# A change to a kernel

A Trainium2 kernel in raw Bass. Each change is traced through the code before it is run; then its result is given, and at the end why.

## The inputs

From the reference program:

~~~python
kernel_name = 'mk_cond_resid_d2_seqx_r8_54c99b'
~~~

The reference program's inputs, by name, type and shape:

~~~text
x: float32 [64, 32, 512]
itok_B_8_3872: int32 [64]
itok_B_2_6: int32 [64]
L0_cond_log_dt: float32 [32]
L0_cond_C: float32 [32, 64, 2]
L0_cond_log_A_real: float32 [32, 64]
L0_cond_A_imag: float32 [32, 64]
L0_cond_D: float32 [32]
L1_cond_W_gate: float32 [1376, 512]
L1_cond_W_up: float32 [1376, 512]
L1_cond_W_down: float32 [512, 1376]
L1_cond_A_gate: float32 [1, 16, 16, 512]
L1_cond_B_gate: float32 [1, 16, 1376, 16]
L1_cond_A_up: float32 [1, 16, 16, 512]
L1_cond_B_up: float32 [1, 16, 1376, 16]
L1_cond_A_down: float32 [1, 16, 16, 1376]
L1_cond_B_down: float32 [1, 16, 512, 16]
~~~

## The kernel

This version passes the check below. Parts that the changes do not touch are left out, as marked.

~~~python
from contextlib import ExitStack
import concourse.bass as bass
from concourse import mybir
F32 = mybir.dt.float32
F32R = mybir.dt.float32r
I32 = mybir.dt.int32
ALU = mybir.AluOpType
ACT = mybir.ActivationFunctionType
P = 128
NB, NH, NL = 64, 32, 512
KB = NL // P
NM = 64
NF = 1376
FB = -(-NF // P)
FLAST = NF - (FB - 1) * P
R = 16
BT = 4
NT = NB // BT
LR = BT * R
CH = [(0, 512), (512, 512), (1024, NF - 1024)]
NC = len(CH)
BLK = [(0, 4), (4, 4), (8, 3)]
WG = 2 * NF
BW = WG + NL
AW = KB * 2 * R + FB * R
DA_W = 288
DB_W = NL - DA_W
RS = 3
RC = 4
PAIRS = NH // 2
PA, PB = 32, 16
HG = 8
NG = NH // HG
LOG2E, LN2_HI = 1.4426950408889634, 0.693359375
LN2_LO = 0.6931471805599453 - LN2_HI
PI = 3.141592653589793
PI_HI = 3.140625
PI_LO = PI - PI_HI
MAGIC = 12582912.0
ABS_BITS = 0x7FFFFFFF
SCALE = 0.5
N_PRM = 6
def chunk_col(c, up):
    return 2 * CH[c][0] + up * CH[c][1]
def program(nc, xT, xr, wgu, wd, atab, btab, prm, lens, idx, out):
    top = ExitStack()
    with top:
        def sem(name):
            return top.enter_context(nc.semaphore(name))
        def sb(scope, name, shape, dt=F32):
            return scope.enter_context(nc.sbuf_tensor(name, shape, dt))
        kpad = nc.dram_tensor("kpad", (NH, P + NL), F32, kind="Internal")
# ... lines 53 to 66 left out
            small = sb(pk, "small", [P, 28, NH])
            prm_sb = sb(pk, "prm_sb", [P, N_PRM, NH])
            lvec = sb(pk, "lvec", [P, PA + PB])
# ... lines 70 to 78 left out
        with ExitStack() as pa:
            toep = sb(pa, "toep", [P, RC, 2, NL])
            um = sb(pa, "um", [P, RC, 2 * KB * NB])
            cv = sb(pa, "cv", [P, 2, 2 * KB * NB])
            len_i = sb(pa, "len_i", [P, NB], I32)
            len_f = sb(pa, "len_f", [P, NB])
            lcol = sb(pa, "lcol", [P, 2, KB])
            lmask = sb(pa, "lmask", [P, 2, KB, NB])
            stage = sb(pa, "stage", [P, RS, 2 * 512])
        b_raw.append(sb(top, "b_raw1", [LR, 2 * 512]))
# ... lines 89 to 97 left out
        t_hi = sb(top, "t_hi", [P, 2, P], F32R)
        t_lo = sb(top, "t_lo", [P, 2, P], F32R)
        td_m = sb(top, "td_m", [P, 2, LR])
        td_hi = sb(top, "td_hi", [P, P], F32R)
        td_lo = sb(top, "td_lo", [P, P], F32R)
        ht_hi = sb(top, "ht_hi", [P, FB, P], F32R)
        ht_lo = sb(top, "ht_lo", [P, FB, P], F32R)
        ps_g = [top.enter_context(nc.psum_tensor(f"ps_g{i}", [P, 512], F32)) for i in range(2)]
        ps_u = [top.enter_context(nc.psum_tensor(f"ps_u{i}", [P, 512], F32)) for i in range(2)]
        ps_da = top.enter_context(nc.psum_tensor("ps_da", [P, 512], F32))
        ps_db = top.enter_context(nc.psum_tensor("ps_db", [P, 512], F32))
        ps_x = [top.enter_context(nc.psum_tensor(f"ps_x{i}", [P, 512], F32)) for i in range(2)]
        ps_k = [ps_da, ps_db]
        ps_c = [ps_g[0], ps_g[1], ps_u[0], ps_u[1]]
        prm_in, len_in, idx_in = sem("prm_in"), sem("len_in"), sem("idx_in")
        x_in = [sem(f"x_in{g}") for g in range(NG)]
        stage_in = [sem(f"stage_in{i}") for i in range(RS)]
        stage_hi, stage_lo = sem("stage_hi"), sem("stage_lo")
        consts, ident_s, amask_ok, amask_ps, amaskt_ok = (sem("consts"), sem("ident_s"), sem("amask_ok"), sem("amask_ps"),
                                                 sem("amaskt_ok"))
        dar_ok = sem("dar_ok")
        steps = sem("steps")
        logmag, mag_done, trig_in, trig_done = sem("logmag"), sem("mag_done"), sem("trig_in"), sem("trig_done")
        ang_in, ang_out, tab_ready = sem("ang_in"), sem("ang_out"), sem("tab_ready")
        k_ps, k_ready, zero_out = sem("k_ps"), sem("k_ready"), sem("zero_out")
        k_out = [sem(f"k_out{g}") for g in range(NG)]
        toep_in = [sem(f"toep_in{i}") for i in range(RC)]
        um_in = [sem(f"um_in{i}") for i in range(RC)]
        um_ready, conv_ps, conv_sb, x1_pool = sem("um_ready"), sem("conv_ps"), sem("conv_sb"), sem("x1_pool")
        x1_dve = sem("x1_dve")
        a_in = sem("a_in")
        ag_ok = sem("ag_ok")
        b_in = [sem("b_in0"), sem("b_in1")]
        bd_in = sem("bd_in")
        b_hi, b_lo = sem("b_hi"), sem("b_lo")
        bd_hi, bd_lo = sem("bd_hi"), sem("bd_lo")
        ad_hi, ad_lo = sem("ad_hi"), sem("ad_lo")
        xt_ok, xhi_ok, xlo_ok = sem("xt_ok"), sem("xhi_ok"), sem("xlo_ok")
        a_ps, tm_ok, thi_ok, tlo_ok = sem("a_ps"), sem("tm_ok"), sem("thi_ok"), sem("tlo_ok")
        g_ps, u_ps, silu_ok, act_ok = sem("g_ps"), sem("u_ps"), sem("silu_ok"), sem("act_ok")
        ht_ps, hthi_ok, htlo_ok = sem("ht_ps"), sem("hthi_ok"), sem("htlo_ok")
        ad_ps = sem("ad_ps")
        res_ps, res_ok = sem("res_ps"), sem("res_ok")
# ... lines 141 to 143 left out
        def wait(eng, s, v):
            if not isinstance(v, int) or v > 0:
                eng.wait_ge(s, v)
        def tiles(eng, body):
            body(0, 0, True, False)
            with eng.Fori(0, NT // 2 - 1) as a:
                body(a, 1, False, False)
                body(a + 1, 0, False, False)
            body(NT // 2 - 1, 1, False, True)
        def chunk_uses(a, q, c):
            return NC * a + (NC * q + c) // 2
        pieces = []
        for c in range(NC):
            for kb in range(KB):
                cols = slice(chunk_col(c, 0), chunk_col(c, 0) + 2 * CH[c][1])
                pieces.append((wgu[kb * P:(kb + 1) * P, cols], w_hi[:, kb, cols], w_lo[:, kb, cols], P, (2 * CH[c][1],)))
        for f0 in range(0, FB - 1, 2):
            pieces.append((wd[f0 * P:(f0 + 2) * P, :].rearrange("(g p) n -> p g n", p=P),
                           wd_hi[:, f0:f0 + 2, 0:NL], wd_lo[:, f0:f0 + 2, 0:NL], P, (2, NL)))
        pieces.append((wd[(FB - 1) * P:NF, :], wd_hi[0:FLAST, FB - 1, 0:NL], wd_lo[0:FLAST, FB - 1, 0:NL], FLAST, (NL,)))
        NP_GU = KB * NC
        def staged(n):
            shape = pieces[n][4]
            size = shape[0] * (shape[1] if len(shape) > 1 else 1)
            v = stage[0:pieces[n][3], n % RS, 0:size]
            return v.rearrange("p (g n) -> p g n", g=2) if len(shape) > 1 else v
        DT, NAR, DAR, DAI = 8, 9, 10, 11
        block = top.enter_context(nc.Block())
        @block.sync
        def _(sp):
            def load_piece(n):
                wait(sp, stage_lo, n - RS + 1)
                sp.dma_start(staged(n), pieces[n][0]).then_inc(stage_in[n % RS], 16)
            def load_x(g):
                hs = slice(g * HG, (g + 1) * HG)
                w = HG * KB * NB
                sp.dma_start(x[:, hs, :, :].rearrange("p h k b -> p (h k b)"),
                             xT[:, g * w:(g + 1) * w]).then_inc(x_in[g], 16)
            def store_taps(g):
                sp.wait_ge(k_ready, g + 1)
                dst = bass.AP(tensor=kpad, offset=g * HG * (P + NL) + P, ap=[[PB, PA], [P + NL, HG], [1, PB]])
                sp.dma_start(dst, k_sb[:, g, :, :]).then_inc(k_out[g], 16)
            def load_toep(pair, slot, group, first):
                sp.wait_ge(k_out[group], 16)
                if not first:
                    sp.wait_ge(conv_ps, pair - RC + 1)
                src = bass.AP(tensor=kpad, offset=pair * (2 * (P + NL)) + 1, ap=[[1, P], [P + NL, 2], [1, NL]])
                sp.dma_start(toep[:, slot, :, :], src).then_inc(toep_in[slot], 16)
            def load_um(pair, slot, first):
                if not first:
                    sp.wait_ge(conv_ps, pair - RC + 1)
                sp.dma_start(um[:, slot, :], xr[bass.ds(pair * P, P), :]).then_inc(um_in[slot], 16)
            def indices(a, q):
                return [sp.value_load(idx_sb[0:1, bass.ds((2 * a + q) * BT + b, 1)], min_val=0, max_val=15)
                        for b in range(BT)]
            def load_a(a, q, ids):
                wait(sp, ag_ok, 2 * a + q)
                wait(sp, ad_lo, 2 * a + q)
                for b in range(BT):
                    src = atab[bass.ds(ids[b], 1), :, :].rearrange("a p n -> (a p) n")
                    sp.dma_start(a_raw[:, b, :], src).then_inc(a_in, 16)
            sp.dma_start(prm_sb[:, :, :], prm.rearrange("p (a h) -> p a h", a=N_PRM)).then_inc(prm_in, 16)
            load_piece(0)
            load_piece(1)
            sp.dma_start(len_i[:, :], lens.partition_broadcast(P)).then_inc(len_in, 16)
            sp.dma_start(idx_sb[0:1, :], idx.partition_broadcast(1)).then_inc(idx_in, 16)
            sp.wait_ge(consts, 1)
            sp.dma_start(kpad.ap()[:, 0:P], zeros[:, :]).then_inc(zero_out, 16)
            load_piece(2)
            for pair in range(RC):
                load_um(pair, pair, True)
            load_x(0)
            load_piece(3)
            load_x(1)
            load_piece(4)
            load_x(2)
            load_piece(5)
            load_piece(6)
            load_piece(7)
            sp.wait_ge(idx_in, 16)
            ids0 = indices(0, 0)
            store_taps(0)
            load_piece(8)
            sp.wait_ge(zero_out, 16)
            for pair in range(RC):
                load_toep(pair, pair, 0, True)
            store_taps(1)
            load_piece(9)
            for pair in range(RC, 2 * RC):
                load_toep(pair, pair % RC, 1, False)
                load_um(pair, pair % RC, False)
            store_taps(2)
            load_piece(10)
            for pair in range(2 * RC, PAIRS):
                load_toep(pair, pair % RC, pair // RC, False)
                load_um(pair, pair % RC, False)
                if pair == 2 * RC:
                    store_taps(3)
                if pair == 2 * RC + 2:
                    load_x(3)
            def load_b(a, q, c, ids):
                n = NC * (2 * a + q) + c
                wait(sp, b_lo, 2 * n - 2)
                slot, w = (NC * q + c) % 2, 2 * CH[c][1]
                for b in range(BT):
                    src = btab[bass.ds(ids[b], 1), :, chunk_col(c, 0):chunk_col(c, 0) + w].rearrange("a r n -> (a r) n")
                    sp.dma_start(b_raw[slot][b * R:(b + 1) * R, 0:w], src).then_inc(b_in[slot], 16)
            def load_bd(a, q, ids):
                wait(sp, bd_lo, 2 * a + q)
                for b in range(BT):
                    src = btab[bass.ds(ids[b], 1), :, WG:BW].rearrange("a r n -> (a r) n")
                    sp.dma_start(bd_raw[b * R:(b + 1) * R, :], src).then_inc(bd_in, 16)
            def store(a, q):
                t = 2 * a + q
                sp.wait_ge(y_ok, 2 * t + 2)
                sp.dma_start(out[bass.ds(t * P, P), :], y_sb[:, :]).then_inc(y_out, 16)
            load_a(0, 0, ids0)
            load_piece(11)
            load_b(0, 0, 0, ids0)
            load_piece(12)
            load_piece(13)
            sp.wait_ge(conv_ps, PAIRS - RC + 2)
            load_b(0, 0, 1, ids0)
            load_bd(0, 0, ids0)
            for n in range(14, len(pieces)):
                load_piece(n)
            def body(a, q, first, last):
                load_b(a, q, 2, indices(a, q))
                na, nq = (a, 1) if q == 0 else (a + 1, 0)
                if not last:
                    ids = indices(na, nq)
                    load_b(na, nq, 0, ids)
                if not first:
                    store(*((a, 0) if q == 1 else (a - 1, 1)))
                if not last:
                    load_a(na, nq, ids)
                    load_bd(na, nq, ids)
                    load_b(na, nq, 1, ids)
# ... lines 282 to 288 left out
        def _(pool):
            nc.gpsimd.memset(zeros[:, :], 0.0).then_inc(consts, 1)
            nc.gpsimd.iota(lvec[:, 0:PA], pattern=[[PB, PA]], base=0, channel_multiplier=0,
                           allow_small_or_imprecise_dtypes=True).then_inc(consts, 1)
            nc.gpsimd.iota(lvec[:, PA:PA + PB], pattern=[[1, PB]], base=0, channel_multiplier=0,
                           allow_small_or_imprecise_dtypes=True).then_inc(consts, 1)
            for i in range(2):
                nc.gpsimd.iota(lcol[:, i, :], pattern=[[P, KB]], base=(P - 1, 0)[i], channel_multiplier=(-1, 1)[i],
                               allow_small_or_imprecise_dtypes=True).then_inc(consts, 1)
            nc.gpsimd.memset(half_pi[:, :], PI / 2).then_inc(consts, 1)
            nc.gpsimd.memset(ident[:, :], 0.0).then_inc(ident_s, 1)
            pool.wait_ge(ident_s, 1)
# ... lines 301 to 314 left out
            def split_lo(n):
                pool.wait_ge(stage_hi, n + 1)
                nc.gpsimd.tensor_tensor(pieces[n][2], staged(n), pieces[n][1].bitcast(F32),
                                        ALU.subtract).then_inc(stage_lo, 1)
            def add_conv(pair):
                pool.wait_ge(conv_sb, pair + 1)
                v = x[:, 2 * pair:2 * pair + 2, :, :].rearrange("p h k b -> p (h k b)")
                nc.gpsimd.tensor_tensor(v, v, cv[:, pair % 2, :], ALU.add).then_inc(x1_pool, 1)
            split_lo(0)
            pool.wait_ge(consts, 6)
            pool.wait_ge(dar_ok, 1)
            for g in range(NG):
                shape = [P, HG, PA + PB]
                nc.gpsimd.tensor_tensor(gg[:, g], small[:, DAR, g * HG:(g + 1) * HG].unsqueeze(2).broadcast_to(shape),
                                        lvec[:, :].unsqueeze(1).broadcast_to(shape), ALU.mult).then_inc(logmag, 1)
            for n in range(1, 10):
                split_lo(n)
# ... lines 332 to 334 left out
            def pack_a(t):
                src = a_raw[:, :, 0:KB * 2 * R].rearrange("p b (k r) -> p k b r", r=R)
                nc.gpsimd.tensor_copy(a_gu[:, :, :, :], src).then_inc(ag_ok, 1)
            split_lo(10)
            pool.wait_ge(a_in, 16 * BT)
            pack_a(0)
            for n in range(11, len(pieces)):
                split_lo(n)
            def body(a, q, first, last):
                if not last:
                    t = 2 * a + q + 1
                    pool.wait_ge(res_ps, t)
                    pool.wait_ge(xlo_ok, t)
                    pool.wait_ge(a_ps, t)
                    pool.wait_ge(a_in, 16 * BT * (t + 1))
                    pool.wait_ge(x1_dve, PAIRS - RC)
                    nc.gpsimd.tensor_copy(xt[:, :, :].rearrange("p k (h b) -> p k h b", b=BT),
                                          x[:, :, :, bass.ds(t * BT, BT)].rearrange("p h k b -> p k h b")
                                          ).then_inc(xt_ok, 1)
                    pack_a(t)
            tiles(pool, body)
        @block.scalar
        def _(act):
            def split_hi(n):
                act.wait_ge(stage_in[n % RS], 16 * (n // RS + 1))
                nc.scalar.copy(pieces[n][1], staged(n)).then_inc(stage_hi, 1)
            def trig(g):
                s = g % 2
                act.wait_ge(trig_in, g + 1)
                if g >= 2:
                    act.wait_ge(k_ps, g - 1)
                nc.scalar.activation(e1[0:NM, s, :, :], ab[0:NM, s, :, :], ACT.Sin, bias=half_pi[0:NM, :],
                                     scale=-1.0).then_inc(trig_done, 1)
                nc.scalar.activation(e1[NM:P, s, :, :], rr[NM:P, s, :, :], ACT.Sin).then_inc(trig_done, 1)
                nc.scalar.activation(e2[0:NM, s, :, :], rr[0:NM, s, :, 0:PA], ACT.Sin).then_inc(trig_done, 1)
                nc.scalar.activation(e2[NM:P, s, :, :], ab[NM:P, s, :, 0:PA], ACT.Sin, bias=half_pi[NM:P, :],
                                     scale=-1.0).then_inc(trig_done, 1)
            split_hi(0)
            split_hi(1)
            split_hi(2)
            act.wait_ge(consts, 6)
            act.wait_ge(logmag, NG)
            nc.scalar.activation(gg[:, :, :, :], gg[:, :, :, :], ACT.Exp).then_inc(mag_done, 1)
            act.wait_ge(ang_in, 1)
            nc.scalar.activation(small[:, 16, :], small[:, 14, :], ACT.Sin).then_inc(ang_out, 1)
            nc.scalar.activation(small[:, 17, :], small[:, 15, :], ACT.Sin, bias=half_pi[:, :],
                                 scale=-1.0).then_inc(ang_out, 1)
            first_piece = [3, 8, 9, 9, NP_GU]
            for g in range(NG):
                trig(g)
                for n in range(first_piece[g], first_piece[g + 1]):
                    split_hi(n)
            act.wait_ge(k_ready, NG)
            for g in range(NG):
                act.wait_ge(k_out[g], 16)
            def x_hi_part(a, q, first):
                t = 2 * a + q
                act.wait_ge(xt_ok, t + 1)
                if first:
                    act.wait_ge(conv_ps, PAIRS)
                else:
                    wait(act, u_ps, NC * (t - 1))
                nc.scalar.copy(x_hi[:, q, :, :], xt[:, :, :]).then_inc(xhi_ok, 1)
            def b_hi_part(a, q, c, up):
                n = NC * (2 * a + q) + c
                slot, w = (NC * q + c) % 2, CH[c][1]
                if up == 0:
                    act.wait_ge(b_in[slot], 16 * BT * (chunk_uses(a, q, c) + 1))
                wait(act, u_ps if up else g_ps, n)
                nc.scalar.copy(b_spl[0:LR, up, 0:w], b_raw[slot][:, up * w:(up + 1) * w]).then_inc(b_hi, 1)
            def body(a, q, first, last):
                t = 2 * a + q
                na, nq = (a, 1) if q == 0 else (a + 1, 0)
                act.wait_ge(tm_ok, t + 1)
                wait(act, u_ps, NC * t)
                for up in range(2):
                    src = t_m[up * LR:(up + 1) * LR, :, :].rearrange("p h b -> p (h b)")
                    nc.scalar.copy(t_hi[0:LR, up, :], src).then_inc(thi_ok, 1)
                    nc.scalar.copy(t_hi[LR:P, up, :], src).then_inc(thi_ok, 1)
                if not first:
                    td_hi_part(t - 1)
                def silu(c):
                    n = NC * t + c
                    act.wait_ge(g_ps, n + 1)
                    wait(act, ht_ps, n - 1)
                    s, w = (NC * q + c) % 2, CH[c][1]
                    nc.scalar.activation(h_act[:, s, 0:w], ps_g[s][:, 0:w], ACT.Silu).then_inc(silu_ok, 1)
                def ht_hi_part(c):
                    act.wait_ge(ht_ps, NC * t + c + 1)
                    if c == 0 and first:
                        act.wait_ge(stage_lo, len(pieces))
                    elif c == 0:
                        act.wait_ge(down_ps, t)
                    evacuate(c)
                def evacuate(c):
                    f0, nf = BLK[c]
                    bank = [0, 1, 1][c]
                    if c < NC - 1:
                        nc.scalar.copy(ht_hi[:, f0:f0 + nf, :],
                                       ps_x[bank][:, 0:nf * P].rearrange("p (f t) -> p f t", t=P)).then_inc(hthi_ok, 1)
                    else:
                        nc.scalar.copy(ht_hi[:, f0:f0 + nf - 1, :],
                                       ps_x[bank][:, 0:(nf - 1) * P].rearrange("p (f t) -> p f t", t=P)).then_inc(hthi_ok, 1)
                        nc.scalar.copy(ht_hi[0:FLAST, f0 + nf - 1, :],
                                       ps_x[bank][0:FLAST, (nf - 1) * P:nf * P]).then_inc(hthi_ok, 1)
# ... lines 440 to 451 left out
                nc.scalar.copy(bd_spl[0:LR, :], bd_raw[:, :]).then_inc(bd_hi, 1)
                if first:
                    split_hi(16)
                    split_hi(17)
# ... lines 456 to 459 left out
                silu(2)
                if not last:
                    b_hi_part(na, nq, 0, 0)
                    b_hi_part(na, nq, 0, 1)
                ht_hi_part(1)
                act.wait_ge(res_ps, t + 1)
                wait(act, y_out, 16 * t)
                nc.scalar.copy(y_sb[:, :], ps_x[0][:, :]).then_inc(res_ok, 1)
                if not last:
                    x_hi_part(na, nq, False)
                ht_hi_part(2)
            def td_hi_part(t):
                act.wait_ge(td_ps, t + 1)
                wait(act, y_ps, t)
                nc.scalar.copy(td_hi[:, :], ps_x[1][:, 0:P]).then_inc(tdhi_ok, 1)
            x_hi_part(0, 0, True)
            b_hi_part(0, 0, 0, 0)
            b_hi_part(0, 0, 0, 1)
            split_hi(12)
            split_hi(13)
            tiles(act, body)
            td_hi_part(NT - 1)
        @block.vector
        def _(dve):
            count = [0]
            def step(ins, now=True):
                count[0] += 1
                ins.then_inc(steps, 1)
                if now:
                    dve.wait_ge(steps, count[0])
            def sm(i, n=1):
                return small[:, i:i + n, :]
            V = nc.vector
            def exp_parts(src, at, n):
                q_, s_, r_, k_ = sm(at, n), sm(at + n, n), sm(at + 2 * n, n), sm(at + 3 * n, n)
                step(V.tensor_scalar(r_, src, 88.0, -87.0, ALU.min, ALU.max))
                step(V.tensor_scalar(s_, r_, LOG2E, MAGIC + 127.0, ALU.mult, ALU.add))
                step(V.tensor_scalar(k_, s_, MAGIC + 127.0, None, ALU.subtract))
                step(V.tensor_scalar(s_.bitcast(I32), s_.bitcast(I32), 23, None, ALU.logical_shift_left))
                step(V.scalar_tensor_tensor(out=r_, in0=k_, scalar=-LN2_HI, in1=r_, op0=ALU.mult, op1=ALU.add))
                step(V.scalar_tensor_tensor(out=r_, in0=k_, scalar=-LN2_LO, in1=r_, op0=ALU.mult, op1=ALU.add))
                step(V.tensor_scalar(q_, r_, 1 / 5040, None, ALU.mult))
                for c in (1 / 720, 1 / 120, 1 / 24, 1 / 6, 1 / 2, 1.0):
                    step(V.scalar_tensor_tensor(out=q_, in0=q_, scalar=c, in1=r_, op0=ALU.add, op1=ALU.mult))
                return q_, s_
            def stt(o, i, i0, s, i1, op0, op1):
                step(V.scalar_tensor_tensor(out=sm(o), in0=sm(i0), scalar=s, in1=i1, op0=op0, op1=op1))
            step(V.memset(sgn[0:NM, :], 1.0), False)
            step(V.memset(sgn[NM:P, :], -1.0), False)
            prm_ = lambda i, n=1: prm_sb[:, i:i + n, :]
            dve.wait_ge(prm_in, 16)
            q_, s_ = exp_parts(prm_(0, 2), 0, 2)
            step(V.scalar_tensor_tensor(out=sm(8, 2), in0=q_, scalar=1.0, in1=s_, op0=ALU.add, op1=ALU.mult))
            V.scalar_tensor_tensor(out=sm(DAR), in0=sm(NAR), scalar=-1.0, in1=sm(DT), op0=ALU.mult,
                                   op1=ALU.mult).then_inc(dar_ok, 1)
            step(V.tensor_tensor(sm(DAI), prm_(2), sm(DT), ALU.mult))
            dve.wait_ge(consts, 6)
            step(V.tensor_scalar(sm(12), sm(DAI), 0.5, None, ALU.mult))
            step(V.tensor_scalar(sm(13), sm(12), 1 / PI, MAGIC, ALU.mult, ALU.add))
            step(V.tensor_scalar(sm(13), sm(13), MAGIC, None, ALU.subtract))
            step(V.scalar_tensor_tensor(out=sm(14), in0=sm(13), scalar=-PI_HI, in1=sm(12), op0=ALU.mult, op1=ALU.add))
            step(V.scalar_tensor_tensor(out=sm(14), in0=sm(13), scalar=-PI_LO, in1=sm(14), op0=ALU.mult, op1=ALU.add))
            V.tensor_scalar(sm(15).bitcast(I32), sm(14).bitcast(I32), ABS_BITS, None, ALU.bitwise_and).then_inc(ang_in, 1)
            def phases(g):
                s = g % 2
                hs = slice(g * HG, (g + 1) * HG)
                shape = [P, HG, PA + PB]
                lv = lvec[:, :].unsqueeze(1).broadcast_to(shape)
                dai = small[:, DAI, hs].unsqueeze(2).broadcast_to(shape)
                t_, r_, a_ = th[:, s], rr[:, s], ab[:, s]
                step(V.tensor_tensor(r_, dai, lv, ALU.mult))
                step(V.tensor_scalar(t_, r_, 1 / PI, MAGIC, ALU.mult, ALU.add))
                step(V.tensor_scalar(a_, t_, MAGIC, None, ALU.subtract))
                step(V.scalar_tensor_tensor(out=r_, in0=a_, scalar=-PI_HI, in1=r_, op0=ALU.mult, op1=ALU.add))
                step(V.scalar_tensor_tensor(out=r_, in0=a_, scalar=-PI_LO, in1=r_, op0=ALU.mult, op1=ALU.add))
                V.tensor_scalar(a_.bitcast(I32), r_.bitcast(I32), ABS_BITS, None, ALU.bitwise_and).then_inc(trig_in, 1)
            phases(0)
            dve.wait_ge(dar_ok, 1)
            q_, s_ = exp_parts(sm(DAR), 0, 1)
            step(V.tensor_tensor(sm(4), q_, s_, ALU.mult))
            step(V.scalar_tensor_tensor(out=sm(4), in0=s_, scalar=-1.0, in1=sm(4), op0=ALU.add, op1=ALU.add))
            dve.wait_ge(ang_out, 2)
            SI, CO, EM = 16, 17, 4
            step(V.tensor_tensor(sm(19), sm(SI), sm(SI), ALU.mult))
            step(V.tensor_scalar(sm(20), sm(19), -2.0, 1.0, ALU.mult, ALU.add))
            step(V.tensor_tensor(sm(20), sm(20), sm(EM), ALU.mult))
            step(V.scalar_tensor_tensor(out=sm(20), in0=sm(19), scalar=-2.0, in1=sm(20), op0=ALU.mult, op1=ALU.add))
            step(V.tensor_tensor(sm(21), sm(SI), sm(CO), ALU.mult))
            step(V.tensor_scalar(sm(21), sm(21), 2.0, None, ALU.mult))
            step(V.scalar_tensor_tensor(out=sm(21), in0=sm(EM), scalar=1.0, in1=sm(21), op0=ALU.add, op1=ALU.mult))
            XR, YI = 20, 21
            step(V.tensor_tensor(sm(22), sm(NAR), sm(NAR), ALU.mult), False)
            step(V.tensor_tensor(sm(23), prm_(2), prm_(2), ALU.mult))
            step(V.tensor_tensor(sm(22), sm(22), sm(23), ALU.add))
            step(V.reciprocal(sm(22), sm(22)))
            step(V.tensor_tensor(sm(23), sm(YI), prm_(2), ALU.mult), False)
            step(V.tensor_tensor(sm(24), sm(XR), sm(NAR), ALU.mult))
            step(V.tensor_tensor(sm(23), sm(23), sm(24), ALU.subtract))
            step(V.tensor_tensor(sm(23), sm(23), sm(22), ALU.mult), False)
            step(V.tensor_tensor(sm(24), sm(XR), prm_(2), ALU.mult), False)
            step(V.tensor_tensor(sm(25), sm(YI), sm(NAR), ALU.mult))
            step(V.scalar_tensor_tensor(out=sm(24), in0=sm(24), scalar=-1.0, in1=sm(25), op0=ALU.mult, op1=ALU.subtract))
            step(V.tensor_tensor(sm(24), sm(24), sm(22), ALU.mult))
            step(V.tensor_tensor(sm(25), prm_(3), sm(23), ALU.mult), False)
            step(V.tensor_tensor(sm(26), prm_(4), sm(24), ALU.mult))
            step(V.tensor_tensor(sm(25), sm(25), sm(26), ALU.subtract))
            step(V.tensor_tensor(sm(26), prm_(3), sm(24), ALU.mult), False)
            step(V.tensor_tensor(sm(27), prm_(4), sm(23), ALU.mult))
            step(V.tensor_tensor(sm(26), sm(26), sm(27), ALU.add))
            step(V.tensor_scalar(sm(25), sm(25), sgn[:, :], 2.0, ALU.mult, ALU.mult))
            step(V.tensor_scalar(sm(26), sm(26), -2.0, None, ALU.mult))
            def taps(g):
                dve.wait_ge(k_ps, g + 1)
                step(V.tensor_copy(k_sb[:, g, :, :], ps_k[g % 2][0:PA, 0:HG * PB].rearrange("a (h b) -> a h b", b=PB)))
                V.tensor_tensor(k_sb[0:1, g, :, 0], k_sb[0:1, g, :, 0], prm_sb[0:1, 5, g * HG:(g + 1) * HG],
                                ALU.add).then_inc(k_ready, 1)
            def tables(g):
                s = g % 2
                hs = slice(g * HG, (g + 1) * HG)
                t_, g_, c1, c2 = th[:, s], gg[:, g], e1[:, s], e2[:, s]
                pr = small[:, 25, hs].unsqueeze(2).broadcast_to([P, HG, PA])
                pi_ = small[:, 26, hs].unsqueeze(2).broadcast_to([P, HG, PA])
                step(V.scalar_tensor_tensor(out=g_.bitcast(I32), in0=t_.bitcast(I32), scalar=31, in1=g_.bitcast(I32),
                                            op0=ALU.logical_shift_left, op1=ALU.bitwise_xor))
                dve.wait_ge(trig_done, 4 * g + 4)
                w_ = ab[:, s, :, 0:PA]
                step(V.tensor_tensor(w_, c1[:, :, 0:PA], pr, ALU.mult), False)
                step(V.tensor_tensor(c2, c2, pi_, ALU.mult))
                step(V.tensor_tensor(c2, c2, w_, ALU.add))
                V.tensor_tensor(c2, c2, g_[:, :, 0:PA], ALU.mult).then_inc(tab_ready, 1)
                V.tensor_tensor(c1[:, :, PA:], c1[:, :, PA:], g_[:, :, PA:], ALU.mult).then_inc(tab_ready, 1)
            def two(v):
                return v.rearrange("p (h n) -> p h n", h=2)
            def mask_input(pair, slot):
                dve.wait_ge(um_in[slot], 4 * (pair - slot) + 16)
                V.tensor_tensor(two(um[:, slot, :]), two(um[:, slot, :]), mask_in, ALU.mult).then_inc(um_ready, 1)
            def mask_output(pair, slot):
                dve.wait_ge(conv_ps, pair + 1)
                V.tensor_tensor(two(cv[:, slot % 2, :]), two(ps_c[slot][:, :]), mask_out, ALU.mult).then_inc(conv_sb, 1)
            def add_conv(pair, slot):
                v = x[:, bass.ds(2 * pair, 2), :, :].rearrange("p h k b -> p (h k b)")
                dve.wait_ge(conv_sb, pair + 1)
                V.tensor_tensor(v, v, cv[:, slot % 2, :], ALU.add).then_inc(x1_dve, 1)
            dve.wait_ge(mag_done, 1)
            tables(0)
            dve.wait_ge(len_in, 16)
            step(V.tensor_copy(len_f[:, :], len_i[:, :]))
            for i in range(2):
                for kb in range(KB):
                    step(V.tensor_scalar(lmask[:, i, kb, :], len_f[:, :], lcol[:, i, kb:kb + 1], None, ALU.is_gt), False)
            dve.wait_ge(steps, count[0])
            mask_in, mask_out = (lmask[:, i, :, :].rearrange("p k b -> p (k b)").unsqueeze(1).broadcast_to([P, 2, KB * NB])
                                 for i in range(2))
            taps(0)
            phases(1)
            mask_input(0, 0)
            mask_input(1, 1)
            phases(2)
            tables(1)
            mask_input(2, 2)
            mask_input(3, 3)
            taps(1)
            phases(3)
            tables(2)
            mask_output(0, 0)
            mask_input(4, 0)
            taps(2)
            tables(3)
            mask_input(5, 1)
            mask_output(1, 1)
            taps(3)
            for pair in (2, 3):
                dve.wait_ge(x1_pool, pair - 1)
                mask_output(pair, pair)
            mask_input(6, 2)
            dve.wait_ge(x1_pool, RC)
            for g in range(1, NG - 1):
# ... lines 637 to 652 left out
            V.tensor_copy(amask_t[:, :], ps_x[0][:, 0:LR]).then_inc(amaskt_ok, 1)
            def x_lo_part(a, q, first):
                t = 2 * a + q
                dve.wait_ge(xhi_ok, t + 1)
                V.tensor_tensor(x_lo[:, q, :, :], xt[:, :, :], x_hi[:, q, :, :].bitcast(F32),
                                ALU.subtract).then_inc(xlo_ok, 1)
            def b_lo_part(a, q, c, up):
                n = NC * (2 * a + q) + c
                slot, w = (NC * q + c) % 2, CH[c][1]
                dve.wait_ge(b_hi, 2 * n + up + 1)
                V.tensor_tensor(b_spl[LR:P, up, 0:w], b_raw[slot][:, up * w:(up + 1) * w],
                                b_spl[0:LR, up, 0:w].bitcast(F32), ALU.subtract).then_inc(b_lo, 1)
            def td_lo_part(t):
                dve.wait_ge(tdhi_ok, t + 1)
                V.tensor_tensor(td_lo[:, :], ps_x[1][:, 0:P], td_hi[:, :].bitcast(F32), ALU.subtract).then_inc(tdlo_ok, 1)
            def finish(t):
                dve.wait_ge(y_ps, t + 1)
                dve.wait_ge(res_ok, t + 1)
                V.tensor_tensor(y_sb[:, 0:DA_W], y_sb[:, 0:DA_W], ps_da[:, 0:DA_W], ALU.add).then_inc(y_ok, 1)
                V.tensor_tensor(y_sb[:, DA_W:NL], y_sb[:, DA_W:NL], ps_db[:, 0:DB_W], ALU.add).then_inc(y_ok, 1)
            def body(a, q, first, last):
                t = 2 * a + q
                na, nq = (a, 1) if q == 0 else (a + 1, 0)
# ... lines 676 to 680 left out
                for up in range(2):
                    rows = slice(up * LR, (up + 1) * LR)
                    src = t_m[rows, :, :].rearrange("p h b -> p (h b)")
                    for half in range(2):
                        V.tensor_tensor(t_lo[half * LR:(half + 1) * LR, up, :], src, t_hi[rows, up, :].bitcast(F32),
                                        ALU.subtract).then_inc(tlo_ok, 1)
                if not first:
                    td_lo_part(t - 1)
                def gated(c):
                    n = NC * t + c
                    s, w = (NC * q + c) % 2, CH[c][1]
                    dve.wait_ge(silu_ok, n + 1)
                    dve.wait_ge(u_ps, n + 1)
                    V.tensor_tensor(h_act[:, s, 0:w], h_act[:, s, 0:w], ps_u[s][:, 0:w], ALU.mult).then_inc(act_ok, 1)
                def ht_lo_part(c):
                    f0, nf = BLK[c]
                    bank = [0, 1, 1][c]
                    dve.wait_ge(hthi_ok, (NC + 1) * t + c + 1 + (c == NC - 1))
                    full = nf if c < NC - 1 else nf - 1
                    V.tensor_tensor(ht_lo[:, f0:f0 + full, :],
                                    ps_x[bank][:, 0:full * P].rearrange("p (f t) -> p f t", t=P),
                                    ht_hi[:, f0:f0 + full, :].bitcast(F32), ALU.subtract).then_inc(htlo_ok, 1)
                    if full < nf:
                        V.tensor_tensor(ht_lo[0:FLAST, f0 + full, :], ps_x[bank][0:FLAST, full * P:nf * P],
                                        ht_hi[0:FLAST, f0 + full, :].bitcast(F32), ALU.subtract).then_inc(htlo_ok, 1)
                dve.wait_ge(ad_hi, t + 1)
                ad = a_raw[:, :, KB * 2 * R:AW].rearrange("p b (f r) -> p f b r", r=R)
                cols = lambda w: w[:, :, NL:NL + LR].rearrange("p f (b r) -> p f b r", r=R)
                V.tensor_tensor(cols(wd_lo), ad, cols(wd_hi).bitcast(F32), ALU.subtract).then_inc(ad_lo, 1)
                b_lo_part(a, q, 1, 0)
                gated(0)
# ... lines 712 to 715 left out
                V.tensor_tensor(bd_spl[LR:P, :], bd_raw[:, :], bd_spl[0:LR, :].bitcast(F32),
                                ALU.subtract).then_inc(bd_lo, 1)
                b_lo_part(a, q, 2, 0)
                gated(1)
# ... lines 720 to 743 left out
        def _(pe):
            T = nc.tensor
            def taps(g):
                s = g % 2
                pe.wait_ge(tab_ready, 2 * g + 2)
                if g >= 2:
                    pe.wait_ge(k_ready, g - 1)
                for h in range(HG):
                    last = T.matmul(ps_k[s][0:PA, h * PB:(h + 1) * PB], e2[:, s, h, :], e1[:, s, h, PA:PA + PB],
                                    start=True, stop=True)
                last.then_inc(k_ps, 1)
            def conv(pair, slot, first):
                pe.wait_ge(toep_in[slot], 4 * (pair - slot) + 16)
                pe.wait_ge(um_ready, pair + 1)
                if not first:
                    pe.wait_ge(conv_sb, pair - RC + 1)
                for h in range(2):
                    at = h * KB * NB
                    for d in range(KB):
                        n = (KB - d) * NB
                        last = T.matmul(ps_c[slot][:, at + d * NB:at + KB * NB], toep[:, slot, h, d * P:(d + 1) * P],
                                        um[:, slot, at:at + n], start=(d == 0), stop=(d == KB - 1))
                last.then_inc(conv_ps, 1)
# ... lines 767 to 782 left out
            T.transpose(ps_x[0][:, 0:LR], amask[0:LR, :, :].rearrange("p h b -> p (h b)"),
                        ident[0:LR, 0:LR]).then_inc(amask_ps, 1)
            def body(a, q, first, last):
                t = 2 * a + q
                pe.wait_ge(ag_ok, t + 1)
# ... lines 788 to 791 left out
                for kb in range(KB):
                    w = a_gu[:, 2 * kb:2 * kb + 2, :, :].rearrange("p g b r -> p (g b r)")
                    ins = T.matmul(ps_x[0][:, 0:P], w, xt[:, kb, :], start=(kb == 0), stop=(kb == KB - 1))
                ins.then_inc(a_ps, 1)
                def base(c, up):
                    n = NC * t + c
# ... lines 798 to 810 left out
                def lora(c, up):
                    n = NC * t + c
                    s, w = (NC * q + c) % 2, CH[c][1]
                    ps = (ps_u if up else ps_g)[s]
                    if c == 0 and not up:
                        pe.wait_ge(tlo_ok, 4 * t + 4)
                    pe.wait_ge(b_lo, 2 * n + up + 1)
                    T.matmul(ps[:, 0:w], t_hi[:, up, :], b_spl[:, up, 0:w], start=False, stop=False)
                    T.matmul(ps[:, 0:w], t_lo[:, up, :], b_spl[:, up, 0:w], start=False,
                             stop=True).then_inc(u_ps if up else g_ps, 1)
                def transpose_act(c):
                    f0, nf = BLK[c]
# ... lines 823 to 831 left out
                    for f in range(nf):
                        rows = P if f0 + f < FB - 1 else FLAST
                        ins = T.transpose(ps_x[bank][0:rows, f * P:(f + 1) * P], h_act[:, s, f * P:f * P + rows],
                                          ident[:, :])
                    ins.then_inc(ht_ps, 1)
                def down(f, bank):
                    rows = P if f < FB - 1 else FLAST
                    ps, c0, c1 = ((ps_da, 0, DA_W), (ps_db, DA_W, NL + LR))[bank]
                    for hs, ws in ((ht_hi, wd_hi), (ht_hi, wd_lo), (ht_lo, wd_hi)):
                        ins = T.matmul(ps[:, 0:c1 - c0], hs[0:rows, f, :], ws[0:rows, f, c0:c1],
                                       start=(f == 0 and hs is ht_hi and ws is wd_hi),
                                       stop=(bank == 1 and f == FB - 1 and hs is ht_lo))
                    return ins
                def down_chunk(c):
                    for f in range(BLK[c][0], BLK[c][0] + BLK[c][1]):
                        for bank in range(2):
                            down(f, bank)
# ... lines 849 to 865 left out
                for kb in range(KB):
                    ins = T.transpose(ps_x[0][:, kb * P:(kb + 1) * P], xt[:, kb, :], ident[:, :])
                ins.then_inc(res_ps, 1)
                wait(pe, y_ok, 2 * t)
                if first:
# ... lines 871 to 877 left out
                for f in range(BLK[2][0], FB):
                    ins = down(f, 1)
                ins.then_inc(ad_ps, 1)
                for f in range(BLK[2][0], FB):
                    ins = down(f, 0)
                ins.then_inc(down_ps, 1)
            def transpose_td(t):
                pe.wait_ge(td_ok, t + 1)
                pe.wait_ge(htlo_ok, (NC + 1) * (t + 1))
                T.transpose(ps_x[1][:, 0:P], td_m[:, :, :].rearrange("p a r -> p (a r)"), ident[:, :]).then_inc(td_ps, 1)
            def down_lora(t):
                pe.wait_ge(tdlo_ok, t + 1)
                pe.wait_ge(bd_lo, t + 1)
                for ts, end in ((td_hi, False), (td_lo, True)):
                    T.matmul(ps_da[:, 0:DA_W], ts[:, :], bd_spl[:, 0:DA_W], start=False, stop=end)
                    ins = T.matmul(ps_db[:, 0:DB_W], ts[:, :], bd_spl[:, DA_W:NL], start=False, stop=end,
                                   skip_group_check=True)
                ins.then_inc(y_ps, 1)
            tiles(pe, body)
            transpose_td(NT - 1)
            down_lora(NT - 1)
def kernel(x, itok_B_8_3872, itok_B_2_6, L0_cond_log_dt, L0_cond_C, L0_cond_log_A_real, L0_cond_A_imag, L0_cond_D,
# ... lines 900 to 906 left out
    def interleave(g, u):
        return np.concatenate([m[..., s:s + w] for s, w in CH for m in (g, u)], axis=-1)
# ... lines 909 to 921 left out
    C = np.asarray(L0_cond_C)
# ... lines 923 to 931 left out
    ins = [nc.dram_tensor(k, v.shape, mybir.dt.from_np(v.dtype), kind="ExternalInput").ap() for k, v in arrays.items()]
    out = nc.dram_tensor("out", (NT * P, NL), F32, kind="ExternalOutput").ap()
# ... lines 934 to 938 left out
~~~

## The check

Each version is built for the chip and then run in the instruction-level simulator with its race detector on. The run must end, and the outputs must be finite and agree with the reference within bounds. A version can fail by a data race, a semaphore race, a deadlock, NaN or inf, wrong values, a read of memory that it has not written, or a refusal by the build. The simulator fills memory that was never written with NaN and refuses most reads of bytes that still belong to an earlier tile.

## Change 1, to the kernel above

~~~diff
--- before.py
+++ after.py
@@ -116,6 +116,7 @@
         consts, ident_s, amask_ok, amask_ps, amaskt_ok = (sem("consts"), sem("ident_s"), sem("amask_ok"), sem("amask_ps"),
                                                  sem("amaskt_ok"))
         dar_ok = sem("dar_ok")
+        phase_done, mask_done = sem("phase_done"), sem("mask_done")
         steps = sem("steps")
         logmag, mag_done, trig_in, trig_done = sem("logmag"), sem("mag_done"), sem("trig_in"), sem("trig_done")
         ang_in, ang_out, tab_ready = sem("ang_in"), sem("ang_out"), sem("tab_ready")
@@ -223,17 +224,17 @@
             sp.wait_ge(idx_in, 16)
             ids0 = indices(0, 0)
             store_taps(0)
-            load_piece(8)
             sp.wait_ge(zero_out, 16)
             for pair in range(RC):
                 load_toep(pair, pair, 0, True)
+                if pair % 2:
+                    load_piece(8 + pair // 2)
             store_taps(1)
-            load_piece(9)
+            load_piece(10)
             for pair in range(RC, 2 * RC):
                 load_toep(pair, pair % RC, 1, False)
                 load_um(pair, pair % RC, False)
             store_taps(2)
-            load_piece(10)
             for pair in range(2 * RC, PAIRS):
                 load_toep(pair, pair % RC, pair // RC, False)
                 load_um(pair, pair % RC, False)
@@ -379,7 +380,7 @@
             nc.scalar.activation(small[:, 16, :], small[:, 14, :], ACT.Sin).then_inc(ang_out, 1)
             nc.scalar.activation(small[:, 17, :], small[:, 15, :], ACT.Sin, bias=half_pi[:, :],
                                  scale=-1.0).then_inc(ang_out, 1)
-            first_piece = [3, 8, 9, 9, NP_GU]
+            first_piece = [3, 8, 8, 10, NP_GU]
             for g in range(NG):
                 trig(g)
                 for n in range(first_piece[g], first_piece[g + 1]):
@@ -482,25 +483,31 @@
         @block.vector
         def _(dve):
             count = [0]
-            def step(ins, now=True):
+            def chain(ins, now, beside=None, i=0):
                 count[0] += 1
                 ins.then_inc(steps, 1)
+                if beside is not None:
+                    beside(i)
                 if now:
                     dve.wait_ge(steps, count[0])
+            def step(ins, now=True):
+                chain(ins, now)
             def sm(i, n=1):
                 return small[:, i:i + n, :]
             V = nc.vector
-            def exp_parts(src, at, n):
+            def exp_parts(src, at, n, beside=None):
+                def step(ins, i):
+                    chain(ins, True, beside, i)
                 q_, s_, r_, k_ = sm(at, n), sm(at + n, n), sm(at + 2 * n, n), sm(at + 3 * n, n)
-                step(V.tensor_scalar(r_, src, 88.0, -87.0, ALU.min, ALU.max))
-                step(V.tensor_scalar(s_, r_, LOG2E, MAGIC + 127.0, ALU.mult, ALU.add))
-                step(V.tensor_scalar(k_, s_, MAGIC + 127.0, None, ALU.subtract))
-                step(V.tensor_scalar(s_.bitcast(I32), s_.bitcast(I32), 23, None, ALU.logical_shift_left))
-                step(V.scalar_tensor_tensor(out=r_, in0=k_, scalar=-LN2_HI, in1=r_, op0=ALU.mult, op1=ALU.add))
-                step(V.scalar_tensor_tensor(out=r_, in0=k_, scalar=-LN2_LO, in1=r_, op0=ALU.mult, op1=ALU.add))
-                step(V.tensor_scalar(q_, r_, 1 / 5040, None, ALU.mult))
-                for c in (1 / 720, 1 / 120, 1 / 24, 1 / 6, 1 / 2, 1.0):
-                    step(V.scalar_tensor_tensor(out=q_, in0=q_, scalar=c, in1=r_, op0=ALU.add, op1=ALU.mult))
+                step(V.tensor_scalar(r_, src, 88.0, -87.0, ALU.min, ALU.max), 0)
+                step(V.tensor_scalar(s_, r_, LOG2E, MAGIC + 127.0, ALU.mult, ALU.add), 1)
+                step(V.tensor_scalar(k_, s_, MAGIC + 127.0, None, ALU.subtract), 2)
+                step(V.tensor_scalar(s_.bitcast(I32), s_.bitcast(I32), 23, None, ALU.logical_shift_left), 3)
+                step(V.scalar_tensor_tensor(out=r_, in0=k_, scalar=-LN2_HI, in1=r_, op0=ALU.mult, op1=ALU.add), 4)
+                step(V.scalar_tensor_tensor(out=r_, in0=k_, scalar=-LN2_LO, in1=r_, op0=ALU.mult, op1=ALU.add), 5)
+                step(V.tensor_scalar(q_, r_, 1 / 5040, None, ALU.mult), 6)
+                for i, c in enumerate((1 / 720, 1 / 120, 1 / 24, 1 / 6, 1 / 2, 1.0), 7):
+                    step(V.scalar_tensor_tensor(out=q_, in0=q_, scalar=c, in1=r_, op0=ALU.add, op1=ALU.mult), i)
                 return q_, s_
             def stt(o, i, i0, s, i1, op0, op1):
                 step(V.scalar_tensor_tensor(out=sm(o), in0=sm(i0), scalar=s, in1=i1, op0=op0, op1=op1))
@@ -514,28 +521,52 @@
                                    op1=ALU.mult).then_inc(dar_ok, 1)
             step(V.tensor_tensor(sm(DAI), prm_(2), sm(DT), ALU.mult))
             dve.wait_ge(consts, 6)
-            step(V.tensor_scalar(sm(12), sm(DAI), 0.5, None, ALU.mult))
-            step(V.tensor_scalar(sm(13), sm(12), 1 / PI, MAGIC, ALU.mult, ALU.add))
-            step(V.tensor_scalar(sm(13), sm(13), MAGIC, None, ALU.subtract))
-            step(V.scalar_tensor_tensor(out=sm(14), in0=sm(13), scalar=-PI_HI, in1=sm(12), op0=ALU.mult, op1=ALU.add))
-            step(V.scalar_tensor_tensor(out=sm(14), in0=sm(13), scalar=-PI_LO, in1=sm(14), op0=ALU.mult, op1=ALU.add))
-            V.tensor_scalar(sm(15).bitcast(I32), sm(14).bitcast(I32), ABS_BITS, None, ALU.bitwise_and).then_inc(ang_in, 1)
-            def phases(g):
+            def phase_step(g, i):
                 s = g % 2
                 hs = slice(g * HG, (g + 1) * HG)
                 shape = [P, HG, PA + PB]
-                lv = lvec[:, :].unsqueeze(1).broadcast_to(shape)
-                dai = small[:, DAI, hs].unsqueeze(2).broadcast_to(shape)
                 t_, r_, a_ = th[:, s], rr[:, s], ab[:, s]
-                step(V.tensor_tensor(r_, dai, lv, ALU.mult))
-                step(V.tensor_scalar(t_, r_, 1 / PI, MAGIC, ALU.mult, ALU.add))
-                step(V.tensor_scalar(a_, t_, MAGIC, None, ALU.subtract))
-                step(V.scalar_tensor_tensor(out=r_, in0=a_, scalar=-PI_HI, in1=r_, op0=ALU.mult, op1=ALU.add))
-                step(V.scalar_tensor_tensor(out=r_, in0=a_, scalar=-PI_LO, in1=r_, op0=ALU.mult, op1=ALU.add))
-                V.tensor_scalar(a_.bitcast(I32), r_.bitcast(I32), ABS_BITS, None, ALU.bitwise_and).then_inc(trig_in, 1)
-            phases(0)
+                if i > 0:
+                    dve.wait_ge(phase_done, 5 * g + i)
+                if i == 0:
+                    ins = V.tensor_tensor(r_, small[:, DAI, hs].unsqueeze(2).broadcast_to(shape),
+                                          lvec[:, :].unsqueeze(1).broadcast_to(shape), ALU.mult)
+                elif i == 1:
+                    ins = V.tensor_scalar(t_, r_, 1 / PI, MAGIC, ALU.mult, ALU.add)
+                elif i == 2:
+                    ins = V.tensor_scalar(a_, t_, MAGIC, None, ALU.subtract)
+                elif i == 3:
+                    ins = V.scalar_tensor_tensor(out=r_, in0=a_, scalar=-PI_HI, in1=r_, op0=ALU.mult, op1=ALU.add)
+                elif i == 4:
+                    ins = V.scalar_tensor_tensor(out=r_, in0=a_, scalar=-PI_LO, in1=r_, op0=ALU.mult, op1=ALU.add)
+                else:
+                    ins = V.tensor_scalar(a_.bitcast(I32), r_.bitcast(I32), ABS_BITS, None, ALU.bitwise_and)
+                ins.then_inc(phase_done if i < 5 else trig_in, 1)
+            def phases(g, first=0):
+                for i in range(first, 6):
+                    phase_step(g, i)
+            def length_mask_step(i):
+                if i == 0:
+                    dve.wait_ge(len_in, 16)
+                    V.tensor_copy(len_f[:, :], len_i[:, :]).then_inc(mask_done, 1)
+                elif i <= 2 * KB:
+                    if i == 1:
+                        dve.wait_ge(mask_done, 1)
+                    side, kb = divmod(i - 1, KB)
+                    V.tensor_scalar(lmask[:, side, kb, :], len_f[:, :], lcol[:, side, kb:kb + 1], None,
+                                    ALU.is_gt).then_inc(mask_done, 1)
+            beside = lambda i: phase_step(0, i)
+            chain(V.tensor_scalar(sm(12), sm(DAI), 0.5, None, ALU.mult), True, beside, 0)
+            chain(V.tensor_scalar(sm(13), sm(12), 1 / PI, MAGIC, ALU.mult, ALU.add), True, beside, 1)
+            chain(V.tensor_scalar(sm(13), sm(13), MAGIC, None, ALU.subtract), True, beside, 2)
+            chain(V.scalar_tensor_tensor(out=sm(14), in0=sm(13), scalar=-PI_HI, in1=sm(12), op0=ALU.mult, op1=ALU.add),
+                  True, beside, 3)
+            chain(V.scalar_tensor_tensor(out=sm(14), in0=sm(13), scalar=-PI_LO, in1=sm(14), op0=ALU.mult, op1=ALU.add),
+                  True, beside, 4)
+            V.tensor_scalar(sm(15).bitcast(I32), sm(14).bitcast(I32), ABS_BITS, None, ALU.bitwise_and).then_inc(ang_in, 1)
+            phase_step(0, 5)
             dve.wait_ge(dar_ok, 1)
-            q_, s_ = exp_parts(sm(DAR), 0, 1)
+            q_, s_ = exp_parts(sm(DAR), 0, 1, length_mask_step)
             step(V.tensor_tensor(sm(4), q_, s_, ALU.mult))
             step(V.scalar_tensor_tensor(out=sm(4), in0=s_, scalar=-1.0, in1=sm(4), op0=ALU.add, op1=ALU.add))
             dve.wait_ge(ang_out, 2)
@@ -602,16 +633,11 @@
                 V.tensor_tensor(v, v, cv[:, slot % 2, :], ALU.add).then_inc(x1_dve, 1)
             dve.wait_ge(mag_done, 1)
             tables(0)
-            dve.wait_ge(len_in, 16)
-            step(V.tensor_copy(len_f[:, :], len_i[:, :]))
-            for i in range(2):
-                for kb in range(KB):
-                    step(V.tensor_scalar(lmask[:, i, kb, :], len_f[:, :], lcol[:, i, kb:kb + 1], None, ALU.is_gt), False)
-            dve.wait_ge(steps, count[0])
             mask_in, mask_out = (lmask[:, i, :, :].rearrange("p k b -> p (k b)").unsqueeze(1).broadcast_to([P, 2, KB * NB])
                                  for i in range(2))
             taps(0)
             phases(1)
+            dve.wait_ge(mask_done, 2 * KB + 1)
             mask_input(0, 0)
             mask_input(1, 1)
             phases(2)
~~~

### Trace

1. The hunks in order.
 - Two semaphores are added: `phase_done` and `mask_done`.
 - SP queue: pieces 8 and 9 move into the loop of the first four `load_toep` calls, and piece 10 moves from after `store_taps(2)` to just after `store_taps(1)`. Touches `stage`, `stage_in`, `stage_lo`.
 - ACT: `first_piece` goes from [3,8,9,9,12] to [3,8,8,10,12].
 - DVE helpers: `chain` is added with an optional `beside(i)`. `step` wraps it, and `exp_parts` takes `beside`.
 - DVE setup: the half-angle chain on `small` rows 12 to 15 is interleaved with `phase_step(0, i)`. `phases` now uses `phase_done`. `length_mask_step` writes `len_f` and `lmask` beside the second `exp_parts`.
 - DVE later: the old mask block, with its `len_in` wait and `steps` wait, is removed. `dve.wait_ge(mask_done, 2 * KB + 1)` is added before `mask_input(0, 0)`.

2. Semaphore budget. The printed names come to fewer than a hundred, against the 256 per core that the Trainium skill's overview gives. Two more fit.

3. Stage slots on SP. `load_piece(n)` waits `stage_lo >= n-2`, so piece n-3, the previous tenant of slot n % 3, has been split. Piece 8 (slot 2) waits 6, so piece 5 is finished. Piece 9 (slot 0) waits 7, piece 6 finished. Piece 10 (slot 1) waits 8, piece 7 finished. Piece 11 (slot 2) waits 9, piece 8 finished. `split_lo(n)` itself waits for `stage_hi` n+1, so the ACT reader is finished as well. The issue order is still 8, 9, 10, 11. `RC` is 4, so pairs 1 and 3 give `8 + 0` and `8 + 1`, each loaded once. ACT waits 16*(8//3+1)=48 on slot 2, 64 on slot 0 for piece 9, 64 on slot 1 for piece 10. With one DMA in flight per slot semaphore, no other DMA's increments can fill these counts.

4. ACT piece ranges. g=0 takes 3..7, g=1 none, g=2 takes 8 and 9, g=3 takes 10 and 11. Pieces 3..11 are each split once in order, so the `stage_hi` counts keep their meaning.

5. Can ACT and SP lock? `trig(2)` waits `trig_in` 3 and `k_ps` 1. DVE reaches `phases(2)` after `taps(0)`, `phases(1)` and two mask inputs, which need only um loads already queued. `split_hi(8)` then needs piece 8: SP must pass `store_taps(0)` (`k_ready` 1), `zero_out` and `k_out[0]`, and needs `stage_lo` 6. Pieces 0 to 2 were split before `trig(0)` and 3 to 5 right after it. `split_hi(9)` needs `stage_lo` 7, again a piece from before. None of these needs `trig(3)`.

6. Further along. `trig(3)` waits `trig_in` 4 from `phases(3)`, after `taps(1)`; that needs `k_ps` 2, hence `tables(1)`, hence `trig_done` 8, issued before piece 8 on ACT. `split_hi(10)` needs piece 10, after `store_taps(1)` and `stage_lo` 8, so piece 7 only. SP then runs pairs 4..7, waiting `conv_ps` 1..4, and `store_taps(2)` waits `k_ready` 3. `tables(2)` needs `trig_done` 12, which also precedes pieces 8 and 9.

7. Does `split_hi(11)` block anything SP needs? Piece 11 is issued after all toeplitz loads, which need `conv_ps` up to 12. `tables(3)` needs `trig_done` 16, issued before `split_hi(10)`. The Pool needs `split_lo(1..9)` before the part left out after it; `stage_hi` 10 now comes before `trig(3)` instead of after it, so Pool is released sooner. Pool's `split_lo(10)` needs `split_hi(10)`, which does not depend on piece 11. The PE order of taps and convs is left out, but its inputs all arrive through the chains above. No cycle is found.

8. Does the earlier write of piece 9 touch memory still in use? Pieces 8..11 go to `w_hi` and `w_lo`. The old code already wrote pieces 9 to 11 before waiting `k_ready` NG, while `tables(3)` and `taps(3)` could still read `small`, `gg`, `th`, `e1`, `e2`, `prm_sb`. Only a buffer last read by `trig(3)`, such as `rr`, could be newly exposed. `w_hi` and `w_lo` pieces 0..7 share kb rows spanning the same tensors and were written from the start, so an overlay of just that buffer would be odd; the allocation lines are partly left out.

9. Half-angle chain. Each `chain(..., True, beside, i)` traces the small op, then `phase_step(0, i)`, then `wait_ge(steps, count)`. The next small op reads row 12, 13 or 14 after that wait. Phase step 0 reads row 11, already awaited by the `step` that wrote it, and `lvec`, covered by `consts` 6. The phase ops write only `rr`, `th`, `ab`, disjoint from rows 12..15. The op writing row 15 reads row 14 after the fifth wait, and `ang_in` publishes it.

10. Phase counts. Steps 0..4 each add one to `phase_done`; step i waits 5g+i. For g=0: waits 1,2,3,4,5. For g=1: step 0 leaves 6, step 1 waits 5+1=6. For g=3: step 5 waits 20, the total after four groups. Each count can be reached only by the instruction directly before it in the group. The skill's Vector page warns that a same-engine read-after-write needs a semaphore; here step 1 reads `r_` after the wait for step 0, step 3 reads `a_` after step 2, step 5 reads `r_` after step 4. Each is covered.

11. Reuse of the double buffers. `phases(2)` writes slot 0 with no wait at i=0. Its earlier readers were `trig(0)`, covered by `trig_done` 4 inside `tables(0)`, and DVE reads of `rr`, `th` and `ab`, covered by the `steps` waits of `tables(0)`. `phases(3)` follows `tables(1)` in the same way with `trig_done` 8.

12. Masks beside the exponential. Calls run i=0..12. At i=0: wait `len_in` 16, copy `len_i` to `len_f`, `mask_done` 1. At i=1: wait 1, then side 0, kb 0. At i=4: side 0, kb 3. At i=5: divmod(4,4) is (1,0). At i=8: (1,3), total 9. For i=9..12 nothing is traced. All 2*4 columns of `lmask` are written. `lcol` is covered by `consts` 6, awaited earlier. The first `exp_parts` call leaves `beside` as None, so no mask op is issued there.

13. Could `len_in` stall? SP issues it after `prm` and pieces 0 and 1, whose wait values are not positive and are dropped. It depends on nothing from DVE.

14. Can earlier writing of `lmask` hit a live overlay? `um`, `lcol`, `len_i` and `stage`, its neighbours in the same scope, are filled from the start: `um` by the first SP loads, `lcol` by Pool. `lmask` lies between `lcol` and `stage`, which already must be clear of the live setup buffers. The old code also filled it while the later tables were live. Nothing printed makes the earlier time dangerous.

15. Removed block. It had the `len_in` wait (now at i=0) and `wait_ge(steps, count[0])`. The latter covered mask writes; the `mask_done` 9 wait covers them before `mask_input(0, 0)`, and `mask_output` comes later. Between the old and new places stand `taps(0)` and `phases(1)`, which read no mask. `tables(0)` ends its pending `steps` op with its own waits. `count` is incremented in `chain` with each increment, so later absolute waits agree.

16. New operand legality: the same Vector ops on the same SBUF tiles, starting at partition 0. No two-input op with different start quadrants appears.

17. Weighing. No fault was found. The riskiest new access is `mask_input` reading `lmask` written much earlier under another semaphore, closed by `dve.wait_ge(mask_done, 2 * KB + 1)`; next is ACT waiting for pieces 8 and 9 before `trig(3)`, closed by their needing `k_ready` 1, `zero_out`, `k_out[0]` and `stage_lo` 7, and nothing from `trig(3)`. The forecast is a pass, with residual doubt over the omitted allocation and PE lines.

Verdict before the run: it passes the check (chance of passing: 91 in 100).

### Result

The version passed the check.

## Why change 1 passed

A near version failed with a data race:

~~~text
RaceCondition: Single-core race (core 0)
WRITE(lmask) without proper synchronization with prior op WRITE(lmask) which is DVE instruction #46, but this WRITE is only synchronized with DVE instructions through #45.
Prior Instruction I-1635 : DVE TensorScalarPtr out=[dt.float32@lmask_set+384:[[512, 128], [1, 64]]] in=[dt.float32@len_f_set:[[64, 128], [1, 64]], dt.float32@lcol_set+6:[[8, 128], [1, 1]]] op0=AluOpType.is_gt reverse0=False op1=AluOpType.bypass reverse1=False apply_transpose=False is_tensor_scalar_addr=False is_scalar_tensor_tensor=False is_tensor_tensor_scan=False negate_second_output=False  update:S[mask_done]++1
[cut]
~~~

From that version to this one:

~~~diff
--- before.py
+++ after.py
@@ -508,5 +508,5 @@
                 step(V.tensor_scalar(q_, r_, 1 / 5040, None, ALU.mult), 6)
                 for i, c in enumerate((1 / 720, 1 / 120, 1 / 24, 1 / 6, 1 / 2, 1.0), 7):
-                    step(V.scalar_tensor_tensor(out=q_, in0=q_, scalar=c, in1=r_, op0=ALU.add, op1=ALU.mult), 7)
+                    step(V.scalar_tensor_tensor(out=q_, in0=q_, scalar=c, in1=r_, op0=ALU.add, op1=ALU.mult), i)
                 return q_, s_
             def stt(o, i, i0, s, i1, op0, op1):
~~~

The easiest place to break is the mask work threaded through `exp_parts`. `chain` traces the exponential op, then `beside(i)`, then `dve.wait_ge(steps, count[0])`. That wait covers the exponential op but not the mask op, which increments `mask_done`. Nothing therefore orders one mask write before the next.

This is safe because each call names a different slice. `enumerate((1 / 720, ...), 7)` with `i` passed on gives 7 to 12. Indices 1 to 8 write eight separate `lmask` slices, and 9 to 12 trace nothing. `mask_done` ends at 9, which `dve.wait_ge(mask_done, 2 * KB + 1)` requires before `mask_input(0, 0)`.

The near version passed the constant `7` six times. `divmod(6, 4)` is (1, 2), so the slice starts at 256 + 128 = 384 and reads `lcol` at 6, as the message prints. The second such write is synchronized only through instruction #45, likely the exponential op, while #46 is the earlier write of that slice.

By the code, side 1, kb 3 would also stay unwritten, and the count would reach 13, so a wait for 9 would not cover all the writes (not run). The deciding rule, that two writes of the same bytes on DVE need synchronization between them, such as a covering wait, comes from the message.

On a chip. No chip run of this version is shown, and a pass in the simulator leaves that open.

The trace in hindsight. The forecast was right. Step 12 decided it by listing the indices 0 to 12 and finding eight different slices. It did not say that the `steps` waits leave a mask op unordered with the next one; the near version's message shows that. Step 8 is false in "Only a buffer last read by `trig(3)`, such as `rr`, could be newly exposed": `lvec` has its last printed read in `phases(3)`. The old order finished that read before `split_hi(9)` through the `trig_in` 4 wait, and the new order does not. Steps 8 and 14 rested on left-out allocation lines and a guess about overlays; steps 5 to 7 rested partly on left-out PE order. The pass settles these doubts for the simulator only.

To carry over. When independent writes are threaded between the steps of a chain whose wait counts only the chain's own ops, list the index passed at every call and check that each write names different bytes and that the final count equals the number of writes.
